# A change to a kernel

A Trainium2 kernel in raw Bass. Each change is traced through the code before it is run; then its result is given, and at the end why.

## The inputs

From the reference program:

~~~python
kernel_name = 'mk_gps_d1_gnn_r8_3be802'
~~~

The reference program's inputs, by name, type and shape:

~~~text
x: float32 [1250, 1024]
src: int32 [41250]
dst: int32 [41250]
L0_gnn_rms_w: float32 [1024]
L0_gnn_W_down: float32 [1024, 256]
L0_gnn_Wl: float32 [256, 256]
L0_gnn_Wr: float32 [256, 256]
L0_gnn_att: float32 [4, 64]
L0_gnn_W_up: float32 [256, 1024]
L0_mix_W_q: float32 [1024, 1024]
L0_mix_W_k: float32 [1024, 1024]
L0_mix_W_v: float32 [1024, 1024]
L0_ffn_gate_w: float32 [2, 1024]
L0_ffn_w1: float32 [2, 1024, 512]
L0_ffn_b1: float32 [2, 512]
L0_ffn_w2: float32 [2, 512, 1024]
L0_ffn_b2: float32 [2, 1024]
L0_ffn_sw1: float32 [1024, 512]
L0_ffn_sb1: float32 [512]
L0_ffn_sw2: float32 [512, 1024]
L0_ffn_sb2: float32 [1024]
~~~

## The kernel

This version passes the check below. Parts that the changes do not touch are left out, as marked.

~~~python
import numpy as np
import concourse.bass as bass
from concourse import mybir
from contextlib import ExitStack
f32, i32, bf16 = mybir.dt.float32, mybir.dt.int32, mybir.dt.bfloat16
ALU = mybir.AluOpType
ACT = mybir.ActivationFunctionType
AXX = mybir.AxisListType.X
N, D, HID, H, E = 1250, 1024, 256, 4, 41250
DH = HID // H
PR, T = 125, 10
NB, BR = 5, 250
KD = D // 128
G = 10
BLOCKS = E // G
EP = E // PR
QC = -(-(BLOCKS + N) // 128)
SLOTS = QC + T - 1
ROW = 125
ROWS = E // ROW
FH = 512
XLW, XRW = HID + H, HID + 2 * H
ACT_J = 9
RING = 4
BIG = 1.0e30
RNE = 12582912.0
NEG_SLOPE = 0.2
assert E == BLOCKS * G == PR * EP == ROWS * ROW and EP % G == 0 and QC == NB * KD + 2
class Steps:
    def __init__(self, eng, sem):
        self.eng, self.sem, self.done, self.turn = eng, sem, 0, 0
    def add(self, ins):
        ins.then_inc(self.sem, 1)
        self.done += 1
    def wait(self):
        self.eng.wait_ge(self.sem, self.turn + self.done)
    def link(self, ins):
        self.add(ins)
        self.wait()
    def enter(self, i, per):
        self.start, self.per, self.done = self.done, per, 0
        self.turn = i * per + self.start
    def leave(self, times):
        assert self.done == self.per, (self.done, self.per)
        self.done, self.turn = self.start + times * self.per, 0
def gps_layer(nc, x, src, dst, rms_w, W_down, Wl, Wr, att, W_up, W_q, W_k, W_v,
              gate_w, w1, b1, w2, b2, sw1, sb1, sw2, sb2, out):
    dram = lambda name, shape, dt=f32: nc.dram_tensor(name, shape, dt, kind="Internal").ap()
# ... lines 49 to 52 left out
    q_d = dram("q_d", (NB, 128, KD * BR))
# ... lines 54 to 57 left out
    with ExitStack() as ctx:
        sb = lambda name, shape, dt=f32: ctx.enter_context(nc.sbuf_tensor(name, shape, dt))
        sem = lambda name: ctx.enter_context(nc.semaphore(name))
        WT = sb("WT", [128, 3 * KD * D])
        arena = sb("arena", [128, RING * G * XLW + G * HID])
        blk = sb("blk", [128, 6500])
        wraw = sb("wraw", [128, 2, D])
        wt = WT[:, :].rearrange("p (w k e) -> p w k e", w=3, k=KD)
        w1s = WT[:, 0:3 * 4096].rearrange("p (e k h) -> p e k h", e=3, k=KD)
        w2s = WT[:, 3 * 4096:6 * 4096].rearrange("p (e k d) -> p e k d", e=3, k=4)
        def third(a, n):
            return WT[:, 2 * KD * D + a:2 * KD * D + a + n]
# ... lines 70 to 80 left out
        def second(a, n):
            return WT[:, KD * D + a:KD * D + a + n]
# ... lines 83 to 87 left out
        shiftA, shiftB, before = (second(7632 + PR * i, PR)[0:PR] for i in range(3))
# ... lines 89 to 92 left out
        XL = arena[:, 0:RING * G * XLW].rearrange("p (r j w) -> p r j w", r=RING, j=G)
        msg = arena[:, RING * G * XLW:].rearrange("p (j f) -> p j f", j=G)
        XB = blk[:, 0:2000].rearrange("p (k r) -> p k r", k=KD)
        KVb = blk[:, 2000:4000].rearrange("p (k r) -> p k r", k=KD)
        Qb = blk[:, 4000:6000].rearrange("p (k r) -> p k r", k=KD)
        RH = arena[:, 0:QC * 265].rearrange("p (q w) -> p q w", q=QC)
        acc = blk[0:PR, 0:T * 265].rearrange("p (t w) -> p t w", t=T)
        RH_END = QC * 265
        def lane(a, *shape):
            n = int(np.prod(shape))
            v = arena[:, RH_END + a:RH_END + a + n]
            return v.rearrange("p (j w) -> p j w", w=shape[1]) if len(shape) == 2 else v
        ML = lane(0, QC, H)
        NL = lane(168, QC)
        PF = lane(210, QC + 1)
        FW = lane(254, QC, H)
        BW = lane(422, QC, H)
        FL = lane(590, QC, 9)
        FG = lane(968, QC, 9)
        ends = lane(1346, 4, H)
        edge_pen = lane(1362, 2, QC)
        carry = lane(1446, 3, H)
        XL2 = blk[0:PR, 2650:2650 + T * XLW].rearrange("p (t w) -> p t w", t=T)
        iota_n = blk[:, 5250:5250 + N]
        x1T = arena[:, 0:2000].rearrange("p (k r) -> p k r", k=KD)
        x2T = arena[:, 2000:4000].rearrange("p (k r) -> p k r", k=KD)
        sqT = arena[:, 4000:6000].rearrange("p (k r) -> p k r", k=KD)
        yT = sqT
        hT = arena[:, 6000:9000].rearrange("p (j r) -> p j r", j=12)
        gT = arena[:, 9000:9000 + 2 * N].rearrange("p (k r) -> p k r", k=2)
        xrow = blk[0:PR, 0:2 * D].rearrange("p (k d) -> p k d", k=2)
        qT = blk[:, 2048:4048].rearrange("p (k r) -> p k r", k=KD)
        yrow = blk[0:PR, 4096:4096 + 2 * D].rearrange("p (k d) -> p k d", k=2)
        diff = sb("diff", [128, 128])
        ident = sb("ident", [128, 128])
        ones = sb("ones", [128, 128])
# ... lines 129 to 149 left out
        TAB = sb("TAB", [128, KD, 2 * G], i32)
        XR = sb("XR", [128, RING, XRW])
# ... lines 152 to 157 left out
        MR = sb("MR", [128, QC, H])
        DN = sb("DN", [128, QC, H])
        avg = sb("avg", [128, 128])
        eps = sb("eps", [128, 1])
        gw = sb("gw", [128, KD, 2])
        gwd = sb("gwd", [128, KD])
        b1s = sb("b1s", [128, 12])
        b2s = sb("b2s", [128, 3, KD])
        vb = sb("vb", [128, 2, BR])
        sq = sb("sq", [128, 2, 2 * BR])
        laneT = sq[:, :, :].rearrange("p a b -> p (a b)")[0:H, 0:774].rearrange("p (a l) -> p a l", a=6)
        msk = sq[:, 0, :].rearrange("p (e r) -> p e r", e=2)
        gwb = arena[:, 11500:11500 + KD * 128].rearrange("p (k m) -> p k m", k=KD)
        hot = vb[:, :, :].rearrange("p a b -> p (a b)")[:, 0:3 * PR].rearrange("p (k n) -> p k n", k=3)
        nrm = sb("nrm", [128, 2 * BR])
        gacc = sb("gacc", [128, KD])
        gpart = sb("gpart", [128, KD])
        ps = [ctx.enter_context(nc.psum_tensor(f"ps{i}", [128, 512], f32)) for i in range(8)]
        consts = sem("consts"); dv = sem("dv"); av = sem("av"); pl = sem("pl"); passed = sem("passed")
        ld_small = sem("ld_small"); ld_edges = sem("ld_edges"); ld_x = sem("ld_x"); ld_wd = sem("ld_wd")
        tab_ready = sem("tab_ready"); tab_stored = sem("tab_stored")
# ... lines 179 to 184 left out
        xT_stored = sem("xT_stored"); hT_pe = sem("hT_pe"); hT_act = sem("hT_act"); lr_pe = sem("lr_pe")
        lr_dve = sem("lr_dve"); tabs_ready = sem("tabs_ready"); tabs_stored = sem("tabs_stored")
        w_ld = [sem("w_ld0"), sem("w_ld1")]
        w_pe = sem("w_pe"); w_act = sem("w_act")
# ... lines 189 to 191 left out
        o_stored = [sem("o_stored0"), sem("o_stored1")]
        xb_here = sem("xb_here"); kvq_pe = sem("kvq_pe"); sq_act = sem("sq_act")
        kv_dve = sem("kv_dve"); sq_pe = sem("sq_pe"); norm_act = sem("norm_act")
        block_dve = sem("block_dve"); q_stored = sem("q_stored")
# ... lines 196 to 200 left out
        hot_ready = sem("hot_ready"); slot_pe = sem("slot_pe"); slot_dve = sem("slot_dve")
        self_ready = sem("self_ready"); self_act = sem("self_act"); gnn_ready = sem("gnn_ready")
        gT_pe = sem("gT_pe"); gT_dve = sem("gT_dve")
        ff_w = sem("ff_w"); ff_small = sem("ff_small"); gate_ready = sem("gate_ready")
        xq_here = sem("xq_here"); x1_pe = sem("x1_pe"); x1_dve = sem("x1_dve"); mean_pe = sem("mean_pe")
        cen_dve = sem("cen_dve"); sqr_act = sem("sqr_act"); var_pe = sem("var_pe"); dev_act = sem("dev_act")
        x2_dve = sem("x2_dve"); gate_pe = sem("gate_pe"); mask_dve = sem("mask_dve"); h_pe = sem("h_pe")
        h_dve = sem("h_dve"); h_act = sem("h_act"); y_pe = sem("y_pe"); y_dve = sem("y_dve")
        yT_pe = sem("yT_pe"); yr_act = sem("yr_act"); yr_dve = sem("yr_dve"); out_stored = sem("out_stored")
        block = ctx.enter_context(nc.Block())
        def alone(eng, s, value):
            eng.wait_ge(s, value)
            eng.sem_inc(passed)
        @block.sync
        def _(sp):
            for s in (xT_stored, q_stored, out_stored, *o_stored):
                sp.sem_inc(s)
            sp.dma_start(heads_i, dst[::ROW].rearrange("(a r) -> a r", a=1), allow_slow_non_contiguous=True).then_inc(ld_edges, 16)
            sp.dma_start(src_sb, src.rearrange("(p e) -> p e", p=PR)).then_inc(ld_edges, 16)
            sp.dma_start(dst_sb, dst.rearrange("(p e) -> p e", p=PR)).then_inc(ld_edges, 16)
            sp.dma_start(x_all, x.rearrange("(t p) d -> p t d", p=PR)).then_inc(ld_x, 16)
            sp.dma_start(att8[:, :], att.rearrange("h d -> (h d)").partition_broadcast(128)).then_inc(ld_small, 16)
            sp.dma_start(rmsw[:, :], rms_w.rearrange("(k p) -> p k", p=128), allow_slow_non_contiguous=True).then_inc(ld_small, 16)
            sp.dma_start(gw[:, :, 0], gate_w[0].rearrange("(k p) -> p k", p=128), allow_slow_non_contiguous=True).then_inc(ff_small, 16)
            sp.dma_start(gw[:, :, 1], gate_w[1].rearrange("(k p) -> p k", p=128), allow_slow_non_contiguous=True).then_inc(ff_small, 16)
            for e, (a, c) in enumerate(((b1[0], b2[0]), (b1[1], b2[1]), (sb1, sb2))):
                sp.dma_start(b1s[:, 4 * e:4 * e + 4], a.rearrange("(k p) -> p k", p=128), allow_slow_non_contiguous=True).then_inc(ff_small, 16)
                sp.dma_start(b2s[:, e], c.rearrange("(k p) -> p k", p=128), allow_slow_non_contiguous=True).then_inc(ff_small, 16)
            sp.dma_start(wd, W_down.rearrange("(k p) h -> p k h", p=128)).then_inc(ld_wd, 16)
            sp.dma_start(wl, Wl.rearrange("(k p) h -> p k h", p=128)).then_inc(ld_wd, 16)
# ... lines 231 to 233 left out
            sp.wait_ge(index_ready, 1)
            sp.dma_start(n_d.rearrange("(q p) a -> p (q a)", p=128), ngf[:, :], allow_slow_non_contiguous=True).then_inc(nodes_stored, 16)
            with sp.Fori(0, NB) as b:
                sp.wait_ge(xT_act, 1 + 2 * b + 2)
                sp.wait_ge(xT_dve, 1 + 2 * b + 2)
                sp.dma_start(xnT_d[bass.ds(b, 1)].rearrange("a p f -> (a p) f"),
                             xnTb.rearrange("p k r -> p (k r)")).then_inc(xT_stored, 16)
            sp.wait_ge(tabs_ready, 1)
            sp.dma_start(xl_tab.rearrange("(t p) w -> p t w", p=PR), XLs).then_inc(tabs_stored, 16)
            sp.dma_start(xr_tab.rearrange("(t p) w -> p t w", p=PR), XRs).then_inc(tabs_stored, 16)
            sp.wait_ge(xT_pe, 1 + 4 * NB)
            for w, W in enumerate((W_k, W_q, W_v)):
                with sp.Fori(0, KD // 2) as i:
# ... lines 247 to 253 left out
            def load_x(b):
                sp.dma_start(XB.rearrange("p k r -> p (k r)"),
                             xnT_d[bass.ds(b, 1)].rearrange("a p f -> (a p) f")).then_inc(xb_here, 16)
            def store_chunk(q, e):
                alone(sp, sums, RING + q + 1)
                sp.dma_start(o_d[bass.ds(q, 1)].rearrange("a p f -> (a p) f"), oo[:, e % 2, :]).then_inc(o_stored[e % 2], 16)
                sp.dma_start(m_d[bass.ds(q * 128, 128), :],
                             MR[:, bass.ds(q, 1), :].rearrange("p a h -> p (a h)")).then_inc(stats_stored, 16)
            def edge_block(b, more):
                for e in range(KD):
                    store_chunk(KD * b + e, e)
                    if e == KD - 2 and more:
                        alone(sp, kvq_pe, 1 + KD * b + KD)
                        load_x(b + 1)
                alone(sp, block_dve, 1 + b + 1)
                sp.dma_start(q_d[bass.ds(b, 1)].rearrange("a p f -> (a p) f"),
                             Qb.rearrange("p k r -> p (k r)")).then_inc(q_stored, 16)
            load_x(0)
            with sp.Fori(0, NB - 1) as b:
                edge_block(b, True)
            edge_block(NB - 1, False)
            for q in range(NB * KD, QC):
                store_chunk(q, q)
            sp.wait_ge(kvq_pe, 1 + NB * KD)
            for e, (a, c) in enumerate(((w1[0], w2[0]), (w1[1], w2[1]), (sw1, sw2))):
                sp.dma_start(w1s[:, e], a.rearrange("(k p) h -> p k h", p=128)).then_inc(ff_w, 16)
                sp.dma_start(w2s[:, e], c.rearrange("(k p) d -> p k d", p=128)).then_inc(ff_w, 16)
            sp.dma_start(wraw[:, :, :], W_up.rearrange("(k p) d -> p k d", p=128)).then_inc(ff_w, 16)
            sp.wait_ge(stats_stored, 16 * QC)
            sp.wait_ge(nodes_stored, 16)
            sp.dma_start(ML, m_d.rearrange("(l j) h -> l j h", j=QC)).then_inc(lanes_here, 16)
            sp.dma_start(NL, n_d.rearrange("(l j) a -> l (j a)", j=QC)).then_inc(lanes_here, 16)
            sp.wait_ge(o_stored[0], 1 + 16 * (QC // 2))
            sp.wait_ge(o_stored[1], 1 + 16 * (QC // 2))
            sp.dma_start(RH[:, :, 0:HID], o_d.rearrange("q p f -> p q f")).then_inc(o_here, 16)
            sp.wait_ge(q_stored, 1 + 16 * NB)
            sp.dma_start(XL2, xl_tab.rearrange("(t p) w -> p t w", p=PR)).then_inc(xl2_here, 16)
            sp.wait_ge(factors_ready, 1)
            sp.dma_start(f_d.rearrange("(l j) w -> l j w", j=QC), FL).then_inc(factors_stored, 16)
            sp.wait_ge(factors_stored, 16)
            sp.dma_start(FG, f_d.rearrange("(q p) w -> p q w", p=128)).then_inc(factors_here, 16)
            sp.wait_ge(gT_pe, NB)
            with sp.Fori(0, NB) as b:
                alone(sp, x1_dve, 1 + KD * b)
                sp.dma_start(xrow, x[bass.ds(b * BR, BR), :].rearrange("(k p) d -> p k d", p=PR)).then_inc(xq_here, 16)
                sp.dma_start(qT.rearrange("p k r -> p (k r)"),
                             q_d[bass.ds(b, 1)].rearrange("a p f -> (a p) f")).then_inc(xq_here, 16)
                alone(sp, yr_act, 1 + 2 * b + 2)
                alone(sp, yr_dve, 1 + 2 * b + 2)
                sp.dma_start(out[bass.ds(b * BR, BR), :].rearrange("(k p) d -> p k d", p=PR), yrow).then_inc(out_stored, 16)
            sp.wait_ge(out_stored, 1 + 16 * NB)
        @block.gpsimd
        def _(pool):
            g = nc.gpsimd
            at = Steps(pool, pl)
            g.memset(bidx[:, QC:], 0)
            g.memset(eps[:, :], 1e-5).then_inc(consts, 1)
            g.iota(diff[:, :], pattern=[[1, 128]], base=0, channel_multiplier=-1, allow_small_or_imprecise_dtypes=True).then_inc(consts, 1)
            g.iota(cols[:, :], pattern=[[1, 128]], base=0, channel_multiplier=0, allow_small_or_imprecise_dtypes=True).then_inc(consts, 1)
            g.iota(gid[:, :], pattern=[[128, QC]], base=0, channel_multiplier=1, allow_small_or_imprecise_dtypes=True).then_inc(consts, 1)
            g.iota(nid[:, :], pattern=[[PR, T]], base=0, channel_multiplier=1, allow_small_or_imprecise_dtypes=True).then_inc(consts, 1)
            pool.wait_ge(rows_wanted, 1)
            for t in range(T):
                g.indirect_dma_start(row_i[:, t, :], None, dst.rearrange("(r w) -> r w", w=ROW),
                                     bass.IndirectOffsetOnAxis(ridx[:, t:t + 1], 0)).then_inc(rows_here, 16)
            pool.wait_ge(index_ready, 1)
            pool.wait_ge(tab_stored, 16)
            pool.wait_ge(tabs_stored, 32)
            at.link(g.tensor_copy(bcol[:, 0:1], bidx[:, 0:1]))
            g.indirect_dma_start(TAB[:, 0, :], None, edge_tab[:, :],
                                 bass.IndirectOffsetOnAxis(bcol[:, 0:1], 0)).then_inc(tab_here[0], 16)
            def gather(q, e, uses, last=False):
                r, nxt = e % RING, (e + 1) % KD
                alone(pool, sums, RING + q + 1 - RING)
                if not last:
                    at.add(g.tensor_copy(bcol[:, nxt:nxt + 1], bidx[:, bass.ds(q + 1, 1)]))
                at.add(g.tensor_copy(ncol[:, r:r + 1], nidx[:, bass.ds(q, 1)]))
                alone(pool, pl, at.turn + at.done)
                if not last:
                    g.indirect_dma_start(TAB[:, nxt, :], None, edge_tab[:, :],
                                         bass.IndirectOffsetOnAxis(bcol[:, nxt:nxt + 1], 0)).then_inc(tab_here[nxt], 16)
                alone(pool, tab_here[e], 16 * uses)
                g.indirect_dma_start(XR[:, r, :], None, xr_tab[:, :],
                                     bass.IndirectOffsetOnAxis(ncol[:, r:r + 1], 0)).then_inc(xl_here[r], 16)
                for j in range(G):
                    g.indirect_dma_start(XL[:, r, j, :], None, xl_tab[:, :],
                                         bass.IndirectOffsetOnAxis(TAB[:, e, j:j + 1], 0)).then_inc(xl_here[r], 16)
            with pool.Fori(0, NB) as b:
                at.enter(b, 2 * KD)
                for e in range(KD):
                    gather(KD * b + e, e, b + 1)
            at.leave(NB)
            gather(NB * KD, 0, NB + 1)
            gather(NB * KD + 1, 1, NB + 1, last=True)
            pool.wait_ge(block_dve, 1 + NB)
            pool.wait_ge(q_stored, 1 + 16 * NB)
            g.iota(iota_n, pattern=[[1, N]], base=0, channel_multiplier=0, allow_small_or_imprecise_dtypes=True).then_inc(consts, 1)
        @block.scalar
        def _(act):
# ... lines 353 to 367 left out
            for w in range(3):
# ... lines 369 to 374 left out
                with act.Fori(0, KD // 2) as i:
                    for k in range(2):
# ... lines 377 to 380 left out
                        last.then_inc(w_act, 1)
            def weigh(q, e):
                r = e % RING
                act.wait_ge(scores, q + 1)
                a.activation(sc[:, r], sc[:, r], ACT.Exp).then_inc(exps, 1)
                act.wait_ge(exps, q + 1)
                for j in range(ACT_J):
                    for h in range(H):
                        m = XL[:, r, j, h * DH:h * DH + DH]
                        last = a.mul(m, m, sc[:, r, j, h:h + 1])
                last.then_inc(mul_act, 1)
            weigh(0, 0)
            weigh(1, 1)
            with act.Fori(0, NB) as b:
                for e in range(KD):
# ... lines 396 to 399 left out
                    if e >= 2:
                        alone(act, kv_dve, 1 + u - 1)
                        alone(act, sq_pe, u - 1)
                    act.wait_ge(kvq_pe, 1 + u + 1)
                    a.copy(vb[:, k, :], ps[2 + k][:, 0:BR])
                    a.copy(Qb[:, e, :], ps[k][:, BR:2 * BR])
                    a.activation(sq[:, k, :], ps[k][:, 0:2 * BR], ACT.Square).then_inc(sq_act, 1)
                    if e == KD - 1:
                        act.wait_ge(sq_pe, KD * b + KD)
                        a.activation(nrm[:, :], ps[4][:, 0:2 * BR], ACT.Sqrt).then_inc(norm_act, 1)
                    weigh(u + 2, e + 2)
            act.wait_ge(shift_ready, 1)
            a.activation(FL[:, :, 0:H], FL[:, :, 0:H], ACT.Exp).then_inc(factor_act, 1)
            act.wait_ge(self_ready, 1)
            a.activation(es[:, 0], es[:, 0], ACT.Exp).then_inc(self_act, 1)
            act.wait_ge(ff_small, 16 * 8)
            with act.Fori(0, NB) as b:
                alone(act, yT_pe, 1 + 4 * b)
                act.wait_ge(cen_dve, b + 1)
                a.activation(sqT, x2T, ACT.Square).then_inc(sqr_act, 1)
                alone(act, x2_dve, 1 + b)
                act.wait_ge(var_pe, b + 1)
                a.activation(nrm[:, 0:BR], ps[3][:, 0:BR], ACT.Sqrt, bias=eps[:, :]).then_inc(dev_act, 1)
                for j in range(12):
                    if j < 8:
                        act.wait_ge(h_dve, 8 * b + j + 1)
                        a.activation(hT[:, j], hT[:, j], ACT.Relu, bias=b1s[:, j:j + 1]).then_inc(h_act, 1)
                    else:
                        act.wait_ge(h_pe, 12 * b + j + 1)
                        a.activation(hT[:, j], ps[j % 2][:, 0:BR], ACT.Relu, bias=b1s[:, j:j + 1]).then_inc(h_act, 1)
                alone(act, out_stored, 1 + 16 * b)
                for k in range(2):
                    act.wait_ge(yT_pe, 1 + 4 * b + 2 * k + 1)
                    a.copy(yrow[:, k, 0:512], ps[4 + 2 * k][0:PR, :]).then_inc(yr_act, 1)
        @block.vector
        def _(dve):
            for s in (x1_dve, block_dve, x2_dve, xT_dve, lr_dve, kv_dve, slot_dve, y_dve, mask_dve, yr_dve, *([sums] * RING)):
                dve.sem_inc(s)
            v = nc.vector
            at = Steps(dve, dv)
            bc = lambda ap, shape: ap.to_broadcast(shape)
            TT, TS, STT, RED = v.tensor_tensor, v.tensor_scalar, v.scalar_tensor_tensor, v.tensor_reduce
# ... lines 442 to 463 left out
            at.link(RED(ix[:, 0, 0:T], cmp1[:, :, 0:ROW], AXX, ALU.add))
            STT(ix[:, 2, 0:T], ix[:, 1, 0:T], float(ROW), ix[:, 0, 0:T], ALU.mult, ALU.add).then_inc(first_edges, 1)
            dve.wait_ge(first_edges, 1)
            first = ix[:, 2, 0:T]
            def floor_div(to, a, d, margin, w):
                at.link(TS(ix[:, w, 0:T], a, 1.0 / d, -margin, ALU.mult, ALU.add))
                at.link(TS(to, ix[:, w, 0:T], RNE, -RNE, ALU.add, ALU.add))
# ... lines 471 to 670 left out
            with dve.Fori(0, SLOTS // 3) as i:
# ... lines 672 to 679 left out
                for k in range(3):
# ... lines 681 to 683 left out
                    alone(dve, slot_dve, 1 + s)
                    dve.wait_ge(slot_pe, 1 + s + 1)
                    TT(at_t, at_t, ps[k][0:PR, 0:265], ALU.add).then_inc(slot_dve, 1)
            dve.wait_ge(slot_dve, 1 + SLOTS)
            has = acc[:, :, 264:265]
            wide = lambda ap: ap.to_broadcast([PR, T, H])
            at.link(TS(es[:, 1, :, 0:1], has, -1.0, 1.0, ALU.mult, ALU.add))
            at.link(TT(es[:, 0], esel[:, :, :], wide(es[:, 1, :, 0:1]), ALU.mult))
            at.link(TT(es[:, 1], es[:, 0], acc[:, :, HID + H:HID + 2 * H], ALU.add))
            TT(es[:, 0], esel[:, :, :], es[:, 1], ALU.subtract).then_inc(self_ready, 1)
            dve.wait_ge(self_act, 1)
            dve.wait_ge(xl2_here, 16)
# ... lines 696 to 704 left out
            for b in range(NB):
                dve.wait_ge(gT_pe, b + 1)
                v.tensor_copy(gT[:, :, b * BR:b * BR + BR], ps[3 + b % 2][:, 0:2 * BR].rearrange("p (k r) -> p k r", k=2)).then_inc(gT_dve, 1)
            dve.wait_ge(ff_small, 16 * 8)
            TT(gwd[:, :], gw[:, :, 1], gw[:, :, 0], ALU.subtract)
            TT(b2s[:, 0], b2s[:, 0], b2s[:, 1], ALU.add)
            dve.wait_ge(ld_small, 32)
            at.link(v.memset(msk[:, :, :], 0.0))
            at.link(TT(b2s[:, 0], b2s[:, 0], b2s[:, 2], ALU.add))
            v.tensor_copy(gwb[:, :, :], gwd[:, :, None].to_broadcast([128, KD, 128])).then_inc(gate_ready, 1)
            with dve.Fori(0, NB) as b:
                at.enter(b, 1)
                alone(dve, y_dve, 1 + KD * b)
                for e in range(KD):
                    dve.wait_ge(x1_pe, KD * b + e + 1)
                    STT(x1T[:, e], qT[:, e], gacc[:, e:e + 1], ps[e % 2][:, 0:BR], ALU.mult, ALU.add).then_inc(x1_dve, 1)
                dve.wait_ge(mean_pe, b + 1)
                TT(x2T, x1T, ps[2][:, None, 0:BR].to_broadcast([128, KD, BR]), ALU.subtract).then_inc(cen_dve, 1)
                dve.wait_ge(dev_act, b + 1)
                at.link(v.reciprocal(nrm[:, 0:BR], nrm[:, 0:BR]))
                TT(x2T, x2T, nrm[:, None, 0:BR].to_broadcast([128, KD, BR]), ALU.mult).then_inc(x2_dve, 1)
                dve.wait_ge(gate_pe, b + 1)
                TS(msk[:, 0, :], ps[2][:, 0:BR], 0.0, None, ALU.is_le)
                TS(msk[:, 1, :], ps[2][:, 0:BR], 0.0, None, ALU.is_gt).then_inc(mask_dve, 1)
                alone(dve, mask_dve, 1 + b + 1)
                for j in range(8):
                    dve.wait_ge(h_pe, 12 * b + j + 1)
                    TT(hT[:, j], ps[j % 2][:, 0:BR], msk[:, j // 4, :], ALU.mult).then_inc(h_dve, 1)
                for e in range(KD):
                    dve.wait_ge(y_pe, KD * b + e + 1)
                    STT(yT[:, e], ps[e % 2][:, 0:BR], b2s[:, 0, e:e + 1], x1T[:, e], ALU.add, ALU.add).then_inc(y_dve, 1)
                alone(dve, out_stored, 1 + 16 * b)
                for k in range(2):
                    dve.wait_ge(yT_pe, 1 + 4 * b + 2 * k + 2)
                    v.tensor_copy(yrow[:, k, 512:], ps[5 + 2 * k][0:PR, :]).then_inc(yr_dve, 1)
        @block.tensor
        def _(pe):
            for s in (w_pe, kvq_pe, hT_pe, lr_pe, yT_pe, xT_pe, slot_pe):
                pe.sem_inc(s)
            mm = nc.tensor.matmul
            def chain(out_ap, pairs, start=True, stop=True):
                for n, (l, r) in enumerate(pairs):
                    last = mm(out_ap, l, r, start=start and n == 0, stop=stop and n == len(pairs) - 1)
                return last
            pe.wait_ge(dv, 1)
            pe.wait_ge(heads_f, 1)
            mm(ps[7][:, 0:ROWS], ones[0:1, :], heads[0:1], start=True, stop=True).then_inc(heads_bc, 1)
            pe.wait_ge(first_edges, 1)
            chain(ps[6][0:PR, 0:T], [(shiftA, ix[:, 2, 0:T]), (shiftB, ix[:, 2, 1:T + 1])]).then_inc(next_edges, 1)
            pe.wait_ge(unaligned, 1)
            mm(ps[5][0:PR, 0:T], before, ix[:, 7, 0:T], start=True, stop=True)
            mm(ps[5][0:PR, 16:16 + T], ones[0:PR, 0:PR], ix[:, 7, 0:T], start=True, stop=True).then_inc(unaligned_sums, 1)
            pe.wait_ge(hits, 1)
            chain(ps[4][:, 0:2 * QC], [p for t in range(T) for p in
                  ((stepR[:, t, :], hitA[:, t, :]), (onesb[:, :], hitB[:, t, :]))]).then_inc(group_counts, 1)
            pe.wait_ge(wd_ready, 1)
            with pe.Fori(0, NB) as b:
                for k in range(2):
                    for h in range(2):
# ... lines 764 to 767 left out
                        for c in range(4):
                            last = nc.tensor.transpose(ps[2 * k + h][:, c * PR:c * PR + PR],
                                                       wraw[0:PR, k, (4 * h + c) * 128:(4 * h + c) * 128 + 128], ident[0:PR, 0:PR])
                        last.then_inc(xT_pe, 1)
                alone(pe, xT_act, 1 + 2 * b + 2)
                alone(pe, xT_dve, 1 + 2 * b + 2)
# ... lines 774 to 793 left out
            with pe.Fori(0, NB) as b:
                alone(pe, xb_here, 16 * (b + 1))
                for e in range(KD):
# ... lines 797 to 800 left out
                    for w, to in ((0, ps[k][:, 0:BR]), (1, ps[k][:, BR:2 * BR]), (2, ps[2 + k][:, 0:BR])):
                        last = chain(to, [(wt[:, w, c, e * 128:e * 128 + 128], XB[:, c, :]) for c in range(KD)])
                    last.then_inc(kvq_pe, 1)
                    for s in ([e - 1] if e else []) + ([e] if e == KD - 1 else []):
                        alone(pe, sq_act, 1 + KD * b + s + 1)
# ... lines 806 to 818 left out
            with pe.Fori(0, SLOTS // 3) as i:
                for k in range(3):
# ... lines 821 to 823 left out
                    alone(pe, hot_ready, s + 1)
                    mm(ps[k][0:PR, 0:265], hot[:, k, :], RH[:, bass.ds(qq, 1), :].rearrange("p a w -> p (a w)"), start=True, stop=True).then_inc(slot_pe, 1)
            pe.wait_ge(gnn_ready, 1)
            for b in range(NB):
                if b >= 2:
                    pe.wait_ge(gT_dve, b - 1)
                for h in range(2):
                    for k in range(2):
                        last = nc.tensor.transpose(ps[3 + b % 2][:, h * BR + k * PR:h * BR + k * PR + PR],
                                                   acc[:, 2 * b + k, h * 128:h * 128 + 128], ident[0:PR, 0:PR])
                last.then_inc(gT_pe, 1)
            pe.wait_ge(gT_dve, NB)
            pe.wait_ge(ff_w, 16 * 7)
            pe.wait_ge(gate_ready, 1)
            with pe.Fori(0, NB) as b:
                alone(pe, xq_here, 32 * (b + 1))
                alone(pe, y_dve, 1 + KD * b)
                for e in range(KD):
                    if e >= 2:
                        alone(pe, x1_dve, 1 + KD * b + e - 1)
                    to = ps[e % 2]
                    cut = slice(e * 128, e * 128 + 128)
                    mm(to[:, 0:PR], xrow[:, 0, cut], ident[0:PR, 0:PR], start=True, stop=False)
                    mm(to[:, PR:BR], xrow[:, 1, cut], ident[0:PR, 0:PR], start=False, stop=False)
                    chain(to[:, 0:BR], [(wraw[:, k, cut], gT[:, k, bass.ds(b * BR, BR)]) for k in range(2)], start=False).then_inc(x1_pe, 1)
                alone(pe, x1_dve, 1 + KD * b + KD)
                alone(pe, mask_dve, 1 + b)
                chain(ps[2][:, 0:BR], [(avg[:, :], x1T[:, k]) for k in range(KD)]).then_inc(mean_pe, 1)
                alone(pe, sqr_act, b + 1)
                chain(ps[3][:, 0:BR], [(avg[:, :], sqT[:, k]) for k in range(KD)]).then_inc(var_pe, 1)
                alone(pe, x2_dve, 1 + b + 1)
                chain(ps[2][:, 0:BR], [(gwb[:, k, :], x2T[:, k]) for k in range(KD)]).then_inc(gate_pe, 1)
                for j in range(12):
                    x, c = j // 4, (j % 4) * 128
                    if 2 <= j < 10:
                        alone(pe, h_dve, 8 * b + j - 1)
                    elif j >= 10:
                        alone(pe, h_act, 12 * b + j - 1)
                    chain(ps[j % 2][:, 0:BR], [(w1s[:, x, k, c:c + 128], x2T[:, k]) for k in range(KD)]).then_inc(h_pe, 1)
                alone(pe, h_act, 12 * b + 12)
                for e in range(KD):
                    if e >= 2:
                        alone(pe, y_dve, 1 + KD * b + e - 1)
                    chain(ps[e % 2][:, 0:BR], [(w2s[:, j // 4, j % 4, e * 128:e * 128 + 128], hT[:, j]) for j in range(12)]).then_inc(y_pe, 1)
                alone(pe, y_dve, 1 + KD * b + KD)
                alone(pe, yr_act, 1 + 2 * b)
                alone(pe, yr_dve, 1 + 2 * b)
                for k in range(2):
                    for h in range(2):
                        for c in range(4):
                            last = nc.tensor.transpose(ps[4 + 2 * k + h][0:PR, c * 128:c * 128 + 128],
                                                       yT[:, 4 * h + c, k * PR:k * PR + PR], ident[:, :])
                        last.then_inc(yT_pe, 1)
_INS = ["x", "src", "dst", "L0_gnn_rms_w", "L0_gnn_W_down", "L0_gnn_Wl", "L0_gnn_Wr", "L0_gnn_att", "L0_gnn_W_up",
        "L0_mix_W_q", "L0_mix_W_k", "L0_mix_W_v", "L0_ffn_gate_w", "L0_ffn_w1", "L0_ffn_b1", "L0_ffn_w2",
        "L0_ffn_b2", "L0_ffn_sw1", "L0_ffn_sb1", "L0_ffn_sw2", "L0_ffn_sb2"]
def kernel(**inputs):
# ... lines 881 to 886 left out
    for name in _INS:
        a = _np.ascontiguousarray(inputs[name])
        arrays[f"in_{name}_dram"] = a
        args.append(nc.dram_tensor(f"in_{name}_dram", a.shape, _mybir.dt.from_np(a.dtype), kind="ExternalInput").ap())
    args.append(nc.dram_tensor("out_0_dram", (1250, 1024), _mybir.dt.float32, kind="ExternalOutput").ap())
# ... lines 892 to 895 left out
~~~

## The check

Each version is built for the chip and then run in the instruction-level simulator with its race detector on. The run must end, and the outputs must be finite and agree with the reference within bounds. A version can fail by a data race, a semaphore race, a deadlock, NaN or inf, wrong values, a read of memory that it has not written, or a refusal by the build. The simulator fills memory that was never written with NaN and refuses most reads of bytes that still belong to an earlier tile. The race detector takes semaphore waits and drains, with what follows from them, as order. Queue order serves between TensorE's matmuls and transposes, except in the row-tile case below; on another engine it does not order a compute instruction's write after an earlier compute instruction's read, whatever the distance. It also counts as data races, when nothing orders them, two engines on one PSUM bank and 32-partition quadrant, reads included; two matmuls from different row tiles of one tiling mode into one bank and quadrant; and two Pool instructions in which different Q7 cores both read or both write the same 16 partitions, the cores being counted from each operand's start partition. A wait on an engine's compute instruction covers its earlier compute instructions. Most reads of SBUF or PSUM bytes last written under another tensor's name are refused, padding included.

## Change 1, to the kernel above

~~~diff
--- before.py
+++ after.py
@@ -114,15 +114,14 @@
         carry = lane(1446, 3, H)
         XL2 = blk[0:PR, 2650:2650 + T * XLW].rearrange("p (t w) -> p t w", t=T)
         iota_n = blk[:, 5250:5250 + N]
-        x1T = arena[:, 0:2000].rearrange("p (k r) -> p k r", k=KD)
-        x2T = arena[:, 2000:4000].rearrange("p (k r) -> p k r", k=KD)
-        sqT = arena[:, 4000:6000].rearrange("p (k r) -> p k r", k=KD)
-        yT = sqT
-        hT = arena[:, 6000:9000].rearrange("p (j r) -> p j r", j=12)
-        gT = arena[:, 9000:9000 + 2 * N].rearrange("p (k r) -> p k r", k=2)
-        xrow = blk[0:PR, 0:2 * D].rearrange("p (k d) -> p k d", k=2)
-        qT = blk[:, 2048:4048].rearrange("p (k r) -> p k r", k=KD)
-        yrow = blk[0:PR, 4096:4096 + 2 * D].rearrange("p (k d) -> p k d", k=2)
+        xrow = arena[0:PR, 0:2 * D].rearrange("p (k d) -> p k d", k=2)
+        qT = arena[:, 2048:4048].rearrange("p (k r) -> p k r", k=KD)
+        sqT = qT
+        gT = arena[:, 4048:4048 + 2 * N].rearrange("p (k r) -> p k r", k=2)
+        rows8 = lambda ap: ap.rearrange("p (k r) -> p k r", k=KD)
+        x1T = [rows8(arena[:, a:a + 2000]) for a in (6548, 8548)]
+        x2T = [rows8(arena[:, 10548:12548]), rows8(blk[:, 0:2000])]
+        hT = blk[:, 2000:5000].rearrange("p (j r) -> p j r", j=12)
         diff = sb("diff", [128, 128])
         ident = sb("ident", [128, 128])
         ones = sb("ones", [128, 128])
@@ -166,12 +165,14 @@
         vb = sb("vb", [128, 2, BR])
         sq = sb("sq", [128, 2, 2 * BR])
         laneT = sq[:, :, :].rearrange("p a b -> p (a b)")[0:H, 0:774].rearrange("p (a l) -> p a l", a=6)
-        msk = sq[:, 0, :].rearrange("p (e r) -> p e r", e=2)
-        gwb = arena[:, 11500:11500 + KD * 128].rearrange("p (k m) -> p k m", k=KD)
+        part = sq[:, :, :].rearrange("p a b -> p (a b)").rearrange("p (k r) -> p k r", k=4)
+        msk = vb[:, :, :]
         hot = vb[:, :, :].rearrange("p a b -> p (a b)")[:, 0:3 * PR].rearrange("p (k n) -> p k n", k=3)
         nrm = sb("nrm", [128, 2 * BR])
         gacc = sb("gacc", [128, KD])
         gpart = sb("gpart", [128, KD])
+        yrow = [blk[0:PR, 5000:5000 + D].rearrange("p (k d) -> p k d", k=2),
+                XR[0:PR, :, :].rearrange("p a b -> p (a b)")[:, 0:D].rearrange("p (k d) -> p k d", k=2)]
         ps = [ctx.enter_context(nc.psum_tensor(f"ps{i}", [128, 512], f32)) for i in range(8)]
         consts = sem("consts"); dv = sem("dv"); av = sem("av"); pl = sem("pl"); passed = sem("passed")
         ld_small = sem("ld_small"); ld_edges = sem("ld_edges"); ld_x = sem("ld_x"); ld_wd = sem("ld_wd")
@@ -201,19 +202,19 @@
         hot_ready = sem("hot_ready"); slot_pe = sem("slot_pe"); slot_dve = sem("slot_dve")
         self_ready = sem("self_ready"); self_act = sem("self_act"); gnn_ready = sem("gnn_ready")
         gT_pe = sem("gT_pe"); gT_dve = sem("gT_dve")
-        ff_w = sem("ff_w"); ff_small = sem("ff_small"); gate_ready = sem("gate_ready")
-        xq_here = sem("xq_here"); x1_pe = sem("x1_pe"); x1_dve = sem("x1_dve"); mean_pe = sem("mean_pe")
+        ff_w = sem("ff_w"); ff_small = sem("ff_small");
+        xrow_here = sem("xrow_here"); q_here = sem("q_here"); slices_dve = sem("slices_dve"); x1_pe = sem("x1_pe"); x1_dve = sem("x1_dve"); mean_pe = sem("mean_pe")
         cen_dve = sem("cen_dve"); sqr_act = sem("sqr_act"); var_pe = sem("var_pe"); dev_act = sem("dev_act")
         x2_dve = sem("x2_dve"); gate_pe = sem("gate_pe"); mask_dve = sem("mask_dve"); h_pe = sem("h_pe")
         h_dve = sem("h_dve"); h_act = sem("h_act"); y_pe = sem("y_pe"); y_dve = sem("y_dve")
-        yT_pe = sem("yT_pe"); yr_act = sem("yr_act"); yr_dve = sem("yr_dve"); out_stored = sem("out_stored")
+        yT_pe = sem("yT_pe"); yr_act = sem("yr_act"); yr_dve = sem("yr_dve"); out_stored = [sem("out_stored0"), sem("out_stored1")]
         block = ctx.enter_context(nc.Block())
         def alone(eng, s, value):
             eng.wait_ge(s, value)
             eng.sem_inc(passed)
         @block.sync
         def _(sp):
-            for s in (xT_stored, q_stored, out_stored, *o_stored):
+            for s in (xT_stored, q_stored, *o_stored, *out_stored):
                 sp.sem_inc(s)
             sp.dma_start(heads_i, dst[::ROW].rearrange("(a r) -> a r", a=1), allow_slow_non_contiguous=True).then_inc(ld_edges, 16)
             sp.dma_start(src_sb, src.rearrange("(p e) -> p e", p=PR)).then_inc(ld_edges, 16)
@@ -292,16 +293,29 @@
             sp.dma_start(f_d.rearrange("(l j) w -> l j w", j=QC), FL).then_inc(factors_stored, 16)
             sp.wait_ge(factors_stored, 16)
             sp.dma_start(FG, f_d.rearrange("(q p) w -> p q w", p=128)).then_inc(factors_here, 16)
-            sp.wait_ge(gT_pe, NB)
-            with sp.Fori(0, NB) as b:
-                alone(sp, x1_dve, 1 + KD * b)
-                sp.dma_start(xrow, x[bass.ds(b * BR, BR), :].rearrange("(k p) d -> p k d", p=PR)).then_inc(xq_here, 16)
+            def load_rows(b):
+                sp.dma_start(xrow, x[bass.ds(b * BR, BR), :].rearrange("(k p) d -> p k d", p=PR)).then_inc(xrow_here, 16)
+            def load_q(b):
                 sp.dma_start(qT.rearrange("p k r -> p (k r)"),
-                             q_d[bass.ds(b, 1)].rearrange("a p f -> (a p) f")).then_inc(xq_here, 16)
-                alone(sp, yr_act, 1 + 2 * b + 2)
-                alone(sp, yr_dve, 1 + 2 * b + 2)
-                sp.dma_start(out[bass.ds(b * BR, BR), :].rearrange("(k p) d -> p k d", p=PR), yrow).then_inc(out_stored, 16)
-            sp.wait_ge(out_stored, 1 + 16 * NB)
+                             q_d[bass.ds(b, 1)].rearrange("a p f -> (a p) f")).then_inc(q_here, 16)
+            def store_rows(b):
+                for h in range(2):
+                    alone(sp, yr_act, 1 + 2 * b + h + 1)
+                    alone(sp, yr_dve, 1 + 2 * b + h + 1)
+                    sp.dma_start(out[bass.ds(b * BR, BR), h * 512:h * 512 + 512].rearrange("(k p) d -> p k d", p=PR),
+                                 yrow[h]).then_inc(out_stored[h], 16)
+            sp.wait_ge(slot_dve, 1 + SLOTS)
+            load_rows(0)
+            load_q(0)
+            with sp.Fori(0, NB - 1) as b:
+                alone(sp, x1_pe, KD * b + KD)
+                load_rows(b + 1)
+                alone(sp, slices_dve, 3 * b + 2)
+                load_q(b + 1)
+                store_rows(b)
+            store_rows(NB - 1)
+            for h in range(2):
+                sp.wait_ge(out_stored[h], 1 + 16 * NB)
         @block.gpsimd
         def _(pool):
             g = nc.gpsimd
@@ -413,13 +427,15 @@
             act.wait_ge(self_ready, 1)
             a.activation(es[:, 0], es[:, 0], ACT.Exp).then_inc(self_act, 1)
             act.wait_ge(ff_small, 16 * 8)
-            with act.Fori(0, NB) as b:
-                alone(act, yT_pe, 1 + 4 * b)
+            def squares(b, odd):
                 act.wait_ge(cen_dve, b + 1)
-                a.activation(sqT, x2T, ACT.Square).then_inc(sqr_act, 1)
-                alone(act, x2_dve, 1 + b)
+                a.activation(sqT, x2T[odd], ACT.Square).then_inc(sqr_act, 1)
+            def deviations(b, first=False):
+                if not first:
+                    alone(act, x2_dve, b)
                 act.wait_ge(var_pe, b + 1)
-                a.activation(nrm[:, 0:BR], ps[3][:, 0:BR], ACT.Sqrt, bias=eps[:, :]).then_inc(dev_act, 1)
+                a.activation(nrm[:, 0:BR], ps[2][:, 0:BR], ACT.Sqrt, bias=eps[:, :]).then_inc(dev_act, 1)
+            def feed_forward(b, odd, more):
                 for j in range(12):
                     if j < 8:
                         act.wait_ge(h_dve, 8 * b + j + 1)
@@ -427,13 +443,22 @@
                     else:
                         act.wait_ge(h_pe, 12 * b + j + 1)
                         a.activation(hT[:, j], ps[j % 2][:, 0:BR], ACT.Relu, bias=b1s[:, j:j + 1]).then_inc(h_act, 1)
-                alone(act, out_stored, 1 + 16 * b)
-                for k in range(2):
-                    act.wait_ge(yT_pe, 1 + 4 * b + 2 * k + 1)
-                    a.copy(yrow[:, k, 0:512], ps[4 + 2 * k][0:PR, :]).then_inc(yr_act, 1)
+                if more:
+                    squares(b + 1, 1 - odd)
+                    deviations(b + 1)
+                for h in range(2):
+                    alone(act, out_stored[h], 1 + 16 * b)
+                    act.wait_ge(yT_pe, 4 * b + 2 * h + 1)
+                    a.copy(yrow[h][:, 0, :], ps[6][0:PR, :]).then_inc(yr_act, 1)
+            squares(0, 0)
+            deviations(0, first=True)
+            with act.Fori(0, NB // 2) as i:
+                for odd in range(2):
+                    feed_forward(2 * i + odd, odd, True)
+            feed_forward(NB - 1, 0, False)
         @block.vector
         def _(dve):
-            for s in (x1_dve, block_dve, x2_dve, xT_dve, lr_dve, kv_dve, slot_dve, y_dve, mask_dve, yr_dve, *([sums] * RING)):
+            for s in (block_dve, xT_dve, lr_dve, kv_dve, slot_dve, y_dve, yr_dve, *([sums] * RING)):
                 dve.sem_inc(s)
             v = nc.vector
             at = Steps(dve, dv)
@@ -707,39 +732,83 @@
                 v.tensor_copy(gT[:, :, b * BR:b * BR + BR], ps[3 + b % 2][:, 0:2 * BR].rearrange("p (k r) -> p k r", k=2)).then_inc(gT_dve, 1)
             dve.wait_ge(ff_small, 16 * 8)
             TT(gwd[:, :], gw[:, :, 1], gw[:, :, 0], ALU.subtract)
-            TT(b2s[:, 0], b2s[:, 0], b2s[:, 1], ALU.add)
-            dve.wait_ge(ld_small, 32)
-            at.link(v.memset(msk[:, :, :], 0.0))
+            at.link(TT(b2s[:, 0], b2s[:, 0], b2s[:, 1], ALU.add))
             at.link(TT(b2s[:, 0], b2s[:, 0], b2s[:, 2], ALU.add))
-            v.tensor_copy(gwb[:, :, :], gwd[:, :, None].to_broadcast([128, KD, 128])).then_inc(gate_ready, 1)
-            with dve.Fori(0, NB) as b:
-                at.enter(b, 1)
-                alone(dve, y_dve, 1 + KD * b)
-                for e in range(KD):
-                    dve.wait_ge(x1_pe, KD * b + e + 1)
-                    STT(x1T[:, e], qT[:, e], gacc[:, e:e + 1], ps[e % 2][:, 0:BR], ALU.mult, ALU.add).then_inc(x1_dve, 1)
+            def residual(b, odd, e):
+                dve.wait_ge(x1_pe, KD * b + e + 1)
+                STT(x1T[odd][:, e], qT[:, e], gacc[:, e:e + 1], ps[3 + e % 2][:, 0:BR], ALU.mult, ALU.add).then_inc(x1_dve, 1)
+            def add_slices(s):
+                at.link(TT(part, s[:, 0:4], s[:, 4:8], ALU.add))
+                at.link(TT(part[:, 0:2], part[:, 0:2], part[:, 2:4], ALU.add))
+                TT(part[:, 0], part[:, 0], part[:, 1], ALU.add).then_inc(slices_dve, 1)
+            def centre(b, odd):
+                dve.wait_ge(x1_dve, KD * b + KD)
+                add_slices(x1T[odd])
                 dve.wait_ge(mean_pe, b + 1)
-                TT(x2T, x1T, ps[2][:, None, 0:BR].to_broadcast([128, KD, BR]), ALU.subtract).then_inc(cen_dve, 1)
+                TT(x2T[odd], x1T[odd], ps[5][:, None, 0:BR].to_broadcast([128, KD, BR]), ALU.subtract).then_inc(cen_dve, 1)
+            def sum_squares(b):
+                dve.wait_ge(sqr_act, b + 1)
+                add_slices(sqT)
+            def normalise(b, odd):
                 dve.wait_ge(dev_act, b + 1)
                 at.link(v.reciprocal(nrm[:, 0:BR], nrm[:, 0:BR]))
-                TT(x2T, x2T, nrm[:, None, 0:BR].to_broadcast([128, KD, BR]), ALU.mult).then_inc(x2_dve, 1)
+                TT(x2T[odd], x2T[odd], nrm[:, None, 0:BR].to_broadcast([128, KD, BR]), ALU.mult).then_inc(x2_dve, 1)
+            def gate_sums(b, odd):
+                dve.wait_ge(x2_dve, b + 1)
+                at.link(TS(part[:, 0], x2T[odd][:, 0], gwd[:, 0:1], None, ALU.mult))
+                for k in range(1, KD):
+                    ins = STT(part[:, 0], x2T[odd][:, k], gwd[:, k:k + 1], part[:, 0], ALU.mult, ALU.add)
+                    if k < KD - 1:
+                        at.link(ins)
+                ins.then_inc(slices_dve, 1)
+            def masks(b, hidden):
+                if hidden is not None:
+                    alone(dve, h_dve, hidden)
                 dve.wait_ge(gate_pe, b + 1)
-                TS(msk[:, 0, :], ps[2][:, 0:BR], 0.0, None, ALU.is_le)
-                TS(msk[:, 1, :], ps[2][:, 0:BR], 0.0, None, ALU.is_gt).then_inc(mask_dve, 1)
-                alone(dve, mask_dve, 1 + b + 1)
+                TS(msk[:, 0, :], ps[5][:, 0:BR], 0.0, None, ALU.is_le)
+                TS(msk[:, 1, :], ps[5][:, 0:BR], 0.0, None, ALU.is_gt).then_inc(mask_dve, 1)
+            def feed_forward(b, odd, more):
+                alone(dve, mask_dve, b + 1)
                 for j in range(8):
                     dve.wait_ge(h_pe, 12 * b + j + 1)
                     TT(hT[:, j], ps[j % 2][:, 0:BR], msk[:, j // 4, :], ALU.mult).then_inc(h_dve, 1)
+                    if more:
+                        if j == 0:
+                            alone(dve, q_here, 16 * (b + 2))
+                        residual(b + 1, 1 - odd, j)
+                if more:
+                    centre(b + 1, 1 - odd)
+                    sum_squares(b + 1)
                 for e in range(KD):
                     dve.wait_ge(y_pe, KD * b + e + 1)
-                    STT(yT[:, e], ps[e % 2][:, 0:BR], b2s[:, 0, e:e + 1], x1T[:, e], ALU.add, ALU.add).then_inc(y_dve, 1)
-                alone(dve, out_stored, 1 + 16 * b)
-                for k in range(2):
-                    dve.wait_ge(yT_pe, 1 + 4 * b + 2 * k + 2)
-                    v.tensor_copy(yrow[:, k, 512:], ps[5 + 2 * k][0:PR, :]).then_inc(yr_dve, 1)
+                    STT(x1T[odd][:, e], ps[e % 2][:, 0:BR], b2s[:, 0, e:e + 1], x1T[odd][:, e], ALU.add, ALU.add).then_inc(y_dve, 1)
+                    if more and e == 0:
+                        normalise(b + 1, 1 - odd)
+                    if more and e == 1:
+                        gate_sums(b + 1, 1 - odd)
+                    if more and e == 3:
+                        masks(b + 1, 8 * b + 8)
+                for h in range(2):
+                    alone(dve, out_stored[h], 1 + 16 * b)
+                    dve.wait_ge(yT_pe, 4 * b + 2 * h + 2)
+                    v.tensor_copy(yrow[h][:, 1, :], ps[7][0:PR, :]).then_inc(yr_dve, 1)
+            dve.wait_ge(q_here, 16)
+            for e in range(KD):
+                residual(0, 0, e)
+            centre(0, 0)
+            sum_squares(0)
+            normalise(0, 0)
+            gate_sums(0, 0)
+            masks(0, None)
+            with dve.Fori(0, NB // 2) as i:
+                at.enter(i, 2 * 12)
+                for odd in range(2):
+                    feed_forward(2 * i + odd, odd, True)
+            at.leave(NB // 2)
+            feed_forward(NB - 1, 0, False)
         @block.tensor
         def _(pe):
-            for s in (w_pe, kvq_pe, hT_pe, lr_pe, yT_pe, xT_pe, slot_pe):
+            for s in (w_pe, kvq_pe, hT_pe, lr_pe, xT_pe, slot_pe):
                 pe.sem_inc(s)
             mm = nc.tensor.matmul
             def chain(out_ap, pairs, start=True, stop=True):
@@ -834,46 +903,70 @@
                 last.then_inc(gT_pe, 1)
             pe.wait_ge(gT_dve, NB)
             pe.wait_ge(ff_w, 16 * 7)
-            pe.wait_ge(gate_ready, 1)
-            with pe.Fori(0, NB) as b:
-                alone(pe, xq_here, 32 * (b + 1))
+            def residual(b, e, first=False):
+                if e >= 2 or not first:
+                    alone(pe, x1_dve, KD * b + e - 1)
+                to = ps[3 + e % 2]
+                cut = slice(e * 128, e * 128 + 128)
+                mm(to[:, 0:PR], xrow[:, 0, cut], ident[0:PR, 0:PR], start=True, stop=False)
+                mm(to[:, PR:BR], xrow[:, 1, cut], ident[0:PR, 0:PR], start=False, stop=False)
+                chain(to[:, 0:BR], [(wraw[:, k, cut], gT[:, k, bass.ds(b * BR, BR)]) for k in range(2)], start=False).then_inc(x1_pe, 1)
+            def over_lanes(step, to, weights, done):
+                alone(pe, slices_dve, step)
+                mm(to[:, 0:BR], weights[:, :], part[:, 0], start=True, stop=True).then_inc(done, 1)
+            mean = lambda b: over_lanes(3 * b + 1, ps[5], avg, mean_pe)
+            variance = lambda b: over_lanes(3 * b + 2, ps[2], avg, var_pe)
+            gate = lambda b: over_lanes(3 * b + 3, ps[5], ones, gate_pe)
+            def feed_forward(b, odd, more):
+                alone(pe, x2_dve, b + 1)
                 alone(pe, y_dve, 1 + KD * b)
-                for e in range(KD):
-                    if e >= 2:
-                        alone(pe, x1_dve, 1 + KD * b + e - 1)
-                    to = ps[e % 2]
-                    cut = slice(e * 128, e * 128 + 128)
-                    mm(to[:, 0:PR], xrow[:, 0, cut], ident[0:PR, 0:PR], start=True, stop=False)
-                    mm(to[:, PR:BR], xrow[:, 1, cut], ident[0:PR, 0:PR], start=False, stop=False)
-                    chain(to[:, 0:BR], [(wraw[:, k, cut], gT[:, k, bass.ds(b * BR, BR)]) for k in range(2)], start=False).then_inc(x1_pe, 1)
-                alone(pe, x1_dve, 1 + KD * b + KD)
-                alone(pe, mask_dve, 1 + b)
-                chain(ps[2][:, 0:BR], [(avg[:, :], x1T[:, k]) for k in range(KD)]).then_inc(mean_pe, 1)
-                alone(pe, sqr_act, b + 1)
-                chain(ps[3][:, 0:BR], [(avg[:, :], sqT[:, k]) for k in range(KD)]).then_inc(var_pe, 1)
-                alone(pe, x2_dve, 1 + b + 1)
-                chain(ps[2][:, 0:BR], [(gwb[:, k, :], x2T[:, k]) for k in range(KD)]).then_inc(gate_pe, 1)
                 for j in range(12):
                     x, c = j // 4, (j % 4) * 128
                     if 2 <= j < 10:
                         alone(pe, h_dve, 8 * b + j - 1)
                     elif j >= 10:
                         alone(pe, h_act, 12 * b + j - 1)
-                    chain(ps[j % 2][:, 0:BR], [(w1s[:, x, k, c:c + 128], x2T[:, k]) for k in range(KD)]).then_inc(h_pe, 1)
-                alone(pe, h_act, 12 * b + 12)
+                    chain(ps[j % 2][:, 0:BR], [(w1s[:, x, k, c:c + 128], x2T[odd][:, k]) for k in range(KD)]).then_inc(h_pe, 1)
+                    if more and j < KD:
+                        if j == 0:
+                            alone(pe, xrow_here, 16 * (b + 2))
+                        residual(b + 1, j)
+                    if more and j == 9:
+                        mean(b + 1)
                 for e in range(KD):
-                    if e >= 2:
+                    if e < 2:
+                        alone(pe, h_act, 12 * b + 11 + e)
+                    else:
                         alone(pe, y_dve, 1 + KD * b + e - 1)
-                    chain(ps[e % 2][:, 0:BR], [(w2s[:, j // 4, j % 4, e * 128:e * 128 + 128], hT[:, j]) for j in range(12)]).then_inc(y_pe, 1)
-                alone(pe, y_dve, 1 + KD * b + KD)
-                alone(pe, yr_act, 1 + 2 * b)
-                alone(pe, yr_dve, 1 + 2 * b)
-                for k in range(2):
-                    for h in range(2):
+                    steps = [(w2s[:, j // 4, j % 4, e * 128:e * 128 + 128], hT[:, j]) for j in range(12)]
+                    if e == 0:
+                        chain(ps[0][:, 0:BR], steps[:11], stop=False)
+                        alone(pe, h_act, 12 * b + 12)
+                        chain(ps[0][:, 0:BR], steps[11:], start=False).then_inc(y_pe, 1)
+                    else:
+                        chain(ps[e % 2][:, 0:BR], steps).then_inc(y_pe, 1)
+                    if more and e == 0:
+                        variance(b + 1)
+                    if more and e == 3:
+                        gate(b + 1)
+                for h in range(2):
+                    alone(pe, y_dve, 1 + KD * b + 4 * h + 4)
+                    for k, copied in enumerate((yr_act, yr_dve)):
+                        alone(pe, copied, 1 + 2 * b + h)
                         for c in range(4):
-                            last = nc.tensor.transpose(ps[4 + 2 * k + h][0:PR, c * 128:c * 128 + 128],
-                                                       yT[:, 4 * h + c, k * PR:k * PR + PR], ident[:, :])
+                            last = nc.tensor.transpose(ps[6 + k][0:PR, c * 128:c * 128 + 128],
+                                                       x1T[odd][:, 4 * h + c, k * PR:k * PR + PR], ident[:, :])
                         last.then_inc(yT_pe, 1)
+            pe.wait_ge(xrow_here, 16)
+            for e in range(KD):
+                residual(0, e, first=True)
+            mean(0)
+            variance(0)
+            gate(0)
+            with pe.Fori(0, NB // 2) as i:
+                for odd in range(2):
+                    feed_forward(2 * i + odd, odd, True)
+            feed_forward(NB - 1, 0, False)
 _INS = ["x", "src", "dst", "L0_gnn_rms_w", "L0_gnn_W_down", "L0_gnn_Wl", "L0_gnn_Wr", "L0_gnn_att", "L0_gnn_W_up",
         "L0_mix_W_q", "L0_mix_W_k", "L0_mix_W_v", "L0_ffn_gate_w", "L0_ffn_w1", "L0_ffn_b1", "L0_ffn_w2",
         "L0_ffn_b2", "L0_ffn_sw1", "L0_ffn_sb1", "L0_ffn_sw2", "L0_ffn_sb2"]
~~~

### Trace

1. Hunks, in order.
- Layout: `xrow` arena 0:2048, `qT`=`sqT` 2048:4048, `gT` 4048:6548, `x1T` pair 6548:8548 and 8548:10548. `x2T` pair arena 10548:12548 and blk 0:2000; `hT` blk 2000:5000.
- Scratch: `part` over all of `sq` (4×250), `msk` over `vb`, `yrow[0]` blk 5000:6024, `yrow[1]` in `XR`.
- Semaphores: `xq_here` split, `slices_dve` new, `out_stored` a pair, `gate_ready` gone; pre-increments of `x1_dve`, `x2_dve`, `mask_dve`, `yT_pe` gone.
- SP: loads run ahead, output in halves.
- ACT: `squares`/`deviations` of block b+1 inside block b; deviation reads ps[2].
- - DVE: `add_slices`, `gate_sums`, residual from ps[3]/ps[4], peeled last block.
- PE: one matmul each for mean, variance and gate, interleaved; output through ps[6]/ps[7].

2. Sizes. Arena width is 4·10·260+2560 = 12960, and 12548 fits. `XR` flattened has 4·264 = 1056 columns, against 1024 used. `yrow[0]` ends at 6024 of 6500. No SBUF tensor is added.

3. Does `load_rows(0)` hit live RH bytes? RH is arena 0:11130. SP waits `slot_dve` at 1+SLOTS = 52. Each slot add follows `slot_pe`, so all 51 matmuls have read RH. The removed `gT_pe` wait protected `acc` in blk, where SP no longer loads. `q_stored` was already awaited at 81. No visible later reader uses RH; lines 696 to 704 are left out and cannot be judged.

4. Other aliases. `hT` and `x2T[1]` overlap `acc` and XL2. DVE waits `gT_pe` up to 5 before writing either, after PE's last `acc` transpose. `gT` is written over finished RH. `vb` held `hot`, whose PE reads precede `slot_dve`. `XR` was filled by gathers for the finished edge phase. Every name is a view of the same underlying tensor, so ownership of bytes does not change.

5. Are constants ready without `gate_ready`? `gwd` is written by an unlinked TT, then two `at.link` b2s instructions follow. A wait on the latter covers the former. PE's first `avg` use waits `slices_dve` 1, later on DVE than its setup. The removed msk memset is not needed, since two full TS writes fill `msk`.

6. `at` count per body: `centre` 2, `sum_squares` 2, `normalise` 1, `gate_sums` 1+6 = 7, total 12. `at.enter(i, 2 * 12)` holds two bodies, so `leave` sees 24. The two trips cover blocks 0..3, then block 4 with `more` false adds none.

7. `slices_dve` gets three per block: 3b+1, 3b+2, 3b+3, matching mean, variance and gate. Could DVE overwrite `part[:, 0]` while PE reads it? After mean, DVE waits `mean_pe`. After variance, `normalise` waits `dev_act`, and ACT waited `var_pe`. After gate, `masks` waits `gate_pe`. The in-place stages are linked, and the final unlinked writer is covered by the same chains.

8. Sharing `qT` with `sqT`. ACT squares after `cen_dve`, which follows `x1_dve` 8b+8, so all q reads ended. SP issues `load_q(b+1)` after `slices_dve` 3b+2, so the squares were summed. b=0: threshold 2; b=3: 11. DVE waits `q_here` 16(b+2): 32, then 80 at b=3. Each earlier load was awaited before the next is issued, so increments cannot mix. `xrow_here` has the same shape through `x1_pe` 8b+8, whose last matmul covers earlier ones.

9. Residual banks. Block 0 e=2 waits `x1_dve` 1. Block 1 e=0 waits 7, the e=6 read of ps[3]; e=1 waits 8 for ps[4]. Initial reuse follows `gT_dve` 5. Block 4 e=0 waits 31, again e=6 of block 3.

10. ps[5] and ps[2]. Mean(b+1) could race with mask reads of gate(b). DVE waits `mask_dve` b+1 at the start of the body, before producing the slices. Gate writes after the centring read, through `cen_dve`, `sqr_act` and DVE's wait. Variance(b+1) overwrites ps[2] only after ACT's read, through DVE's wait on `dev_act`. The vector engine has one PSUM tensor input per instruction.

11. ps[0]/ps[1]. j=9 waits `h_dve` 8b+8, the j=7 read. j=10 waits `h_act` 12b+9 and j=11 12b+10. Output e=0 waits 12b+11, so ACT has left ps[0] and hT 0..10 are ready; hT 11 follows 12b+12. The split chain resumes with `start=False` in an undisturbed bank, where by the Trainium skill's PSUM page it accumulates. e=1 also waits 12b+12. The next block waits `y_dve` 1+8b.

12. Could the interleaving deadlock? After j=9 PE waits for slices of b+1, which need residuals 0..7 and DVE's j 0..7, all earlier on PE. DVE then waits `sqr_act`; ACT first needs h 8..11, and PE reaches these after mean. ACT waits `var_pe`, PE issues variance after y e=0, whose ACT inputs are done. DVE consumes y 0, then normalises; y e=2 needs only y 0. DVE waits `gate_pe` after y 3; PE y 3 needs y 1, and gate needs `gate_sums`, after y 1. No cycle appears. SP has `load_rows(b+1)` and `load_q(b+1)` before `store_rows(b)`, needing only block b preparation.

13. `x1T`, `x2T`, masks and `nrm`. DVE overwrites the other `x1T` after waiting `yT_pe` 4b+4 of its last user. The other `x2T` was read by PE two blocks ago, and current h waits cover it; its DVE gate reads are covered through `gate_pe`. `masks(b+1, 8b+8)` waits all h multiplies. `nrm` for b+1 waits `x2_dve` b+1, so normalise b is complete.

14. Output. `yT_pe` is 4b+1 (ps[6], ACT) and 4b+2 (ps[7], DVE), then +3 and +4. PE waits copies 1+2b+h, so each bank was evacuated; earlier code already used `1 + 2 * b`, matching a pre-increment of `yr_act` that is left out. PE writes ps[7] while ACT reads ps[6], different banks. Stores wait both copies; rewriting waits `out_stored[h]` 1+16b. Five stores give the final 81. Half h, row group k maps to slices 4h+c and columns k·PR, correct.

15. Values. Summing eight slices before `avg` equals the former chain. Gate is Σ gwd·x2T summed across partitions with `ones`, equal to `gwb`. `x1T` is overwritten by y only after `x2T` was formed from it.

16. The riskiest new access is the early `load_rows(0)` over RH, closed by `sp.wait_ge(slot_dve, 1 + SLOTS)`; the shared `qT`/`sqT` is closed by `slices_dve` 3b+2. No fault is found in the printed lines, so the forecast is a pass, with some doubt from left-out lines.

Verdict before the run: it passes the check (chance of passing: 86 in 100).

### Result

The version passed the check.

## Why change 1 passed

A near version failed with a data race:

~~~text
PsumBankConflict: PSUM bank conflict (core 0): PE WRITE(ps6) and the earlier Activation READ(ps6) both use PSUM bank 6, partitions 0-31, and nothing orders them: the earlier instruction is Activation instruction #1766 and engine PE is only synchronized with Activation instructions through #1765.
Prior Instruction I-1906 : ACT TensorCopy wait:S[yT_pe]>=R[Activation_tmp_1903] out=[dt.float32@blk_set+5000:[[6500, 125], [1, 512]]] in=[dt.float32@ps6_set:[[512, 125], [1, 512]]]  update:S[yr_act]++1
[cut]
~~~

From that version to this one:

~~~diff
--- before.py
+++ after.py
@@ -953,5 +953,5 @@
                     alone(pe, y_dve, 1 + KD * b + 4 * h + 4)
                     for k, copied in enumerate((yr_act, yr_dve)):
-                        alone(pe, copied, 2 * b + h)
+                        alone(pe, copied, 1 + 2 * b + h)
                         for c in range(4):
                             last = nc.tensor.transpose(ps[6 + k][0:PR, c * 128:c * 128 + 128],
~~~

The easiest place to break is the output path. Each block sends two halves through the same two banks: `ps[6 + k]` is written for h = 0 and again for h = 1, with ACT copying ps[6] and DVE copying ps[7].

Before half h of block b there have been 2b + h copies on each engine. `yr_dve` starts at 1 through the printed `dve.sem_inc(s)` list; the increment for `yr_act` is in left-out lines, but the near version's failure fits it. The wait that covers every earlier copy is therefore `alone(pe, copied, 1 + 2 * b + h)`. At b = 0, h = 1 it asks for 2, reached only after the h = 0 copy.

The near version waits for `2 * b + h`, which is 1 there and met beforehand. Its message names an ACT read of ps6 into `blk_set+5000`, which is `yrow[0]`, the h = 0 copy, with PE synchronized one ACT instruction short. The PE write is likely an h = 1 transpose, since its own line is cut. `yr_dve` and ps[7] have the same gap; the message does not name them.

The deciding rule is one bank and quadrant, two engines, no order. The check and message state it, and the Trainium skill's PSUM page calls it a hardware error. The near version on a chip: not run.

The trace in hindsight. The forecast was right. Step 14 decided it: it matched `1+2b+h` to the evacuated banks and noted that the pre-increment of `yr_act` is left out. The clean run, read with the near failure, settles that doubt.

Step 12 is false in "ACT first needs h 8..11, and PE reaches these after mean": PE calls `mean(b + 1)` at `j == 9`, after issuing h 8 and h 9, so only h 10 and 11 follow it. The absence of a cycle still holds.

Step 3 left open lines 696 to 704, and step 5 rested on the unprinted setup of `avg`; the run found no fault in either.

To carry over. When an output is split into parts that reuse the same PSUM banks, recount the evacuation wait for each part, with any initial increment included, so that it covers the copy just before it and not the one before that.
